# A change to a kernel

A Trainium2 kernel in Tile for eight cores. Each change is traced through the code before it is run; then its result is given, and at the end why.

## The inputs

From the reference program:

~~~python
kernel_name = 'mk_recurrent_d1_jaxref_r4_e6720c'
~~~

The reference program's inputs, by name, type and shape, before any split over the cores:

~~~text
L0_attn_x: bfloat16 [1, 2048, 512]
L0_attn_W_DQ: bfloat16 [128, 512]
L0_attn_W_UQ: bfloat16 [2048, 128]
L0_attn_W_QR: bfloat16 [1024, 128]
L0_attn_W_DKV: bfloat16 [128, 512]
L0_attn_W_UK: bfloat16 [2048, 128]
L0_attn_W_UV: bfloat16 [2048, 128]
L0_attn_W_KR: bfloat16 [64, 512]
L0_attn_W_O: bfloat16 [512, 2048]
L0_ffn_weight: bfloat16 [512, 512]
L0_ffn_lora_A: bfloat16 [8, 16, 512]
L0_ffn_lora_B: bfloat16 [8, 512, 16]
L0_ffn_router_w: bfloat16 [8, 512]
~~~

## The kernel

This version passes the check below.

~~~python
import math
import ml_dtypes
import numpy as np
import concourse.bass as bass
import concourse.tile as tile
from concourse import mybir
BF = mybir.dt.bfloat16
F32 = mybir.dt.float32
ALU = mybir.AluOpType
ACT = mybir.ActivationFunctionType
ENG = mybir.EngineType
GROUP = [list(range(8))]
D = 512
H = 16
NQ = 256
SCALE = 1.0 / math.sqrt(192.0)
CLIP = 80.0
PIECES = ((3, 0), (2, 0), (1, 0), (0, 1), (0, 0))
LIMITS = (math.exp(60.0), 1.0e5)
HI = math.exp(CLIP * SCALE)
LO = math.exp(-CLIP * SCALE)
def input_shard_spec():
    eight = ("core_a", "core_b", "hbm")
    return {
        "L0_attn_W_UQ": (eight, None),
        "L0_attn_W_UK": (eight, None),
        "L0_attn_W_QR": (eight, None),
        "L0_attn_W_UV": (eight, None),
        "L0_attn_W_O": (None, eight),
        "L0_ffn_weight": (eight, None),
    }
def _consts():
    bf = ml_dtypes.bfloat16
    ident = np.eye(128)
    p = np.zeros((64, 64))
    prot = np.zeros((64, 64))
    for j in range(32):
        p[2 * j, j] = 1
        p[2 * j + 1, 32 + j] = 1
        prot[2 * j + 1, j] = -1
        prot[2 * j, 32 + j] = 1
    perm2 = np.zeros((128, 256))
    for b in range(2):
        perm2[64 * b : 64 * b + 64, 64 * b : 64 * b + 64] = p
        perm2[64 * b : 64 * b + 64, 128 + 64 * b : 128 + 64 * b + 64] = prot
    permk = np.zeros((128, 128))
    permk[:64] = np.concatenate([p, prot], axis=1)
    fold = np.tile(np.eye(64), (2, 2))
    cb = np.concatenate([ident, perm2, permk, fold], axis=1).astype(bf)
    inv = 10000.0 ** (-np.arange(0, 64, 2, dtype=np.float32) / 64)
    f = inv[np.arange(128) % 32]
    cfk = np.zeros((8, 128, 256), np.float32)
    cfq = np.zeros((8, 128, 512), np.float32)
    cm = np.zeros((8, 128, 16), np.float32)
    for r in range(8):
        ang = (8 * np.arange(NQ) + r).astype(np.float32)[None, :] * f[:, None]
        cfq[r, :, :256] = np.cos(ang)
        cfq[r, :, 256:] = np.sin(ang)
        ang = (256 * r + np.arange(NQ)).astype(np.float32)[None, :] * f[:64, None]
        cfk[r] = np.concatenate([np.cos(ang), np.sin(ang)], axis=0)
        cm[r] = HI * ((8 * np.arange(16)[None, :] + r) >= np.arange(128)[:, None])
    return cb, cfk, cfq.astype(bf), cm.astype(bf)
def kernel(tc: tile.TileContext, ins: dict, outs: list) -> None:
    nc = tc.nc
    out = outs[0]
    a = {k.replace("L0_", ""): v[:] for k, v in ins.items()}
    cb_np, cfk_np, cfq_np, cm_np = _consts()
    cb_d = nc.inline_tensor(cb_np, name="cbt")
    cfk_d = nc.inline_tensor(cfk_np, name="cfkt")
    cfq_d = nc.inline_tensor(cfq_np, name="cfqt")
    cm_d = nc.inline_tensor(cm_np, name="cmt")
    pid = nc.sync.partition_id()
    with (
        tc.sbuf_pool(name="w", bufs=1) as w,
        tc.sbuf_pool(name="work", bufs=2) as wk,
        tc.psum_pool(name="ps", bufs=2) as ps,
    ):
        wall = w.tile([128, 8, 512], BF, name="wall")
        kc = w.tile([128, 8, NQ], BF, name="kc")
        kr = w.tile([128, 8, NQ], BF, name="kr")
        cn = w.tile([128, 8, NQ], BF, name="cn")
        wfall = w.tile([128, 8, 4, 64], BF, name="wfall")
        bm = w.tile([128, 8, 2, D], BF, name="bm")
        ytiles = [w.tile([128, 8, D], BF, name=f"yall{i}") for i in range(2)]
        ylast = w.tile([128, 8, D], BF, name="ylast")
        rows = lambda t0, t1: (t0[0:64], t0[64:128], t1[0:64], t1[64:96], t1[96:128])
        yall, ysafe = rows(*ytiles), rows(wall, ylast)
        flags = w.tile([16, 8, 32], BF, name="flags")
        with (
            tc.collective(
                replica_groups=GROUP,
                shared_outs=[t[:] for t in (wall, kc, kr, cn, wfall, bm, flags, *ytiles, ylast)],
                sems=17,
            ) as cc,
        ):
            sems = iter(cc.sems)
            yall, ysafe = (dict(zip(PIECES, y)) for y in (yall, ysafe))
            with tc.manual_schedule(engines={ENG.PE, ENG.Activation, ENG.DVE, ENG.Pool, ENG.SP}):
                flag, with_maxima = body(
                    tc, nc, cc, sems, a, out, w, wk, ps, pid,
                    (cb_d, cfk_d, cfq_d, cm_d), (wall, kc, kr, cn, wfall, bm, flags, yall, ysafe),
                )
            unsafe = nc.values_load(flag, min_val=0, max_val=1)
            with tc.If(unsafe != 0, preferred_fallthrough_block=False):
                with_maxima()
def body(tc, nc, cc, sems, a, out, w, wk, ps, pid, consts, shared):
    cb_d, cfk_d, cfq_d, cm_d = consts
    wall, kc, kr, cn, wfall, bm, flags, yall, ysafe = shared
    def send(dst, src, pattern, **sizes):
        sem = next(sems)
        inc = cc.remote_dma_broadcast_einops(dst, src, remote_sem=sem, repeat=pattern, sizes=sizes or None)
        return lambda: cc.wait_inc(sem, inc, acquire=[dst])
    def load(eng, shape, name, src, dtype=BF):
        t = w.tile(shape, dtype, name=name)
        eng.dma_start(out=t[:], in_=src)
        return t
    def mine(src):
        return src[bass.ds(pid, 1)][0]
    heads = lambda ap: ap.rearrange("(h p) c -> p h c", p=128)
    x = a["attn_x"][0]
    cb = load(nc.scalar, [128, 640], "cb", cb_d[:])
    wkr = load(nc.sync, [64, D], "wkr", a["attn_W_KR"])
    wuq = load(nc.scalar, [128, 2, 128], "wuq", heads(a["attn_W_UQ"]))
    wuk = load(nc.scalar, [128, 2, 128], "wuk", heads(a["attn_W_UK"]))
    wqr = load(nc.scalar, [128, 128], "wqr", a["attn_W_QR"])
    xk = w.tile([128, 2, D], BF, name="xk")
    xkv = x.rearrange("(r b p) d -> r b p d", b=2, r=8)
    for b in range(2):
        nc.sync.dma_start(out=xk[:, b, :], in_=xkv[bass.ds(pid, 1), b][0])
    xq = w.tile([128, 2, D], BF, name="xq")
    xqv = x.rearrange("(b p r) d -> r b p d", b=2, r=8)
    nc.sync.dma_start(out=xq[:, 1, :], in_=xqv[bass.ds(pid, 1), 1][0])
    wdkv = load(nc.sync, [128, D], "wdkv", a["attn_W_DKV"])
    cfk = load(nc.sync, [128, 256], "cfk", mine(cfk_d), F32)
    wdq = load(nc.sync, [128, D], "wdq", a["attn_W_DQ"])
    cfq = load(nc.sync, [128, 512], "cfq", mine(cfq_d))
    cm = load(nc.sync, [128, 16], "cm", mine(cm_d))
    nc.scalar.preload_act_table_set("natural_log_exp_and_others")
    ident = cb[:, 0:128]
    perm2 = cb[:, 128:384]
    permk = cb[0:64, 384:512]
    fold = cb[:, 512:640]
    ones = w.tile([128, 128], BF, name="ones")
    nc.gpsimd.memset(ones[:], 1.0)
    eps = w.tile([128, 1], F32, name="eps")
    nc.vector.memset(eps[:], 1e-5)
    def bank(dt=F32, tag="S"):
        return ps.tile([128, 512 if dt == F32 else 1024], dt, tag=tag, name=tag, bufs=dict(S=4, O=2, M=2)[tag])
    def small(dt=F32):
        return bank(dt)
    def misc(dt=F32):
        return bank(dt, "M")
    zero = w.tile([128, 256], BF, name="zero")
    nc.vector.memset(zero[:], 0.0)
    def warm(n):
        t = bank(tag="O")
        for _ in range(n):
            nc.tensor.matmul(t[:, 0:256], zero[:, 0:128], zero[:], start=True, stop=True)
    warm(12)
    flat = lambda t: t.rearrange("p a b -> p (a b)")
    wkrT = w.tile([128, 4, 128], BF, name="wkrT")
    t = small()
    for k in range(4):
        nc.tensor.matmul(
            t[:, 128 * k : 128 * k + 128], wkr[:, 128 * k : 128 * k + 128], permk, start=True, stop=True
        )
    nc.scalar.copy(out=flat(wkrT[:]), in_=t[:])
    wme = w.tile([128, 512], BF, name="wme")
    twme = small()
    for u in range(2):
        nc.tensor.matmul(
            twme[:, 128 * u : 128 * u + 128], wuq[:, u, :], wuk[:, u, :], start=True, stop=True
        )
    nc.tensor.matmul(twme[:, 256:512], wqr[:], perm2, start=True, stop=True)
    nc.scalar.copy(out=wme[:], in_=twme[:])
    got_w = send(wall[:], wme[:], "R p f -> S p R f")
    warm(4)
    wdkvT = w.tile([128, 4, 128], BF, name="wdkvT")
    tdkv = misc(BF)
    for k in range(4):
        nc.tensor.transpose(tdkv[:, 128 * k : 128 * k + 128], wdkv[:, 128 * k : 128 * k + 128], ident)
    class Norm:
        def __init__(self, xt, name):
            self.x = xt
            self.st = w.tile([128, 2, 6], F32, name="st" + name)
            self.mv = w.tile([128, 2, 2], F32, name="mv" + name)
            self.rs = w.tile([128, 2], F32, name="rs" + name)
            self.xn = w.tile([128, 2, D], BF, name="xn" + name)
            self.xT = w.tile([128, 4, NQ], BF, name="xT" + name)
        def stats(self, b):
            nc.vector.bn_stats(out=self.st[:, b, :], in_=self.x[:, b, :])
        def aggr(self, *bs):
            for b in bs:
                nc.vector.bn_aggr(out=self.mv[:, b, :], in_=self.st[:, b, :])
        def rstd(self, bs):
            nc.scalar.activation(out=self.rs[:, bs], in_=self.mv[:, bs, 1], func=ACT.Ln, bias=eps[:])
            nc.scalar.activation(out=self.rs[:, bs], in_=self.rs[:, bs], func=ACT.Exp, scale=-0.5)
        def apply(self, *bs):
            for b in bs:
                nc.vector.tensor_scalar(
                    self.xn[:, b, :], self.x[:, b, :], self.mv[:, b, 0:1], self.rs[:, b : b + 1],
                    ALU.subtract, ALU.mult,
                )
        def transpose(self, b, copy, t):
            for k in range(4):
                nc.tensor.transpose(
                    t[:, 128 * k : 128 * k + 128], self.xn[:, b, 128 * k : 128 * k + 128], ident
                )
            copy(
                out=self.xT[:, :, 128 * b : 128 * b + 128],
                in_=t[:, 0:512].rearrange("p (a b) -> p a b", a=4),
            )
    nk, nq = Norm(xk, "k"), Norm(xq, "q")
    for b in range(2):
        nk.stats(b)
        nk.aggr(b)
        nk.rstd(slice(b, b + 1))
    nc.scalar.copy(out=flat(wdkvT[:]), in_=tdkv[:, 0:512])
    warm(1)
    nk.apply(0, 1)
    nk.transpose(0, nc.vector.tensor_copy, small(BF))
    nk.transpose(1, nc.scalar.copy, small(BF))
    nq.stats(1)
    nq.aggr(1)
    nq.rstd(slice(1, 2))
    nq.apply(1)
    wdqT = w.tile([128, 4, 128], BF, name="wdqT")
    tdq = misc(BF)
    for k in range(4):
        nc.tensor.transpose(tdq[:, 128 * k : 128 * k + 128], wdq[:, 128 * k : 128 * k + 128], ident)
    warm(1)
    kc_me = w.tile([128, NQ], BF, name="kc_me")
    kr_me = w.tile([128, NQ], BF, name="kr_me")
    cn_me = w.tile([128, NQ], BF, name="cn_me")
    t = small()
    for k in range(4):
        nc.tensor.matmul(t[:, 0:NQ], wdkvT[:, k, :], nk.xT[:, k, :], start=k == 0, stop=k == 3)
    nc.scalar.copy(out=kc_me[:], in_=t[:, 0:NQ])
    got_kc = send(kc[:], kc_me[:], "R p f -> S p R f")
    t = small()
    for k in range(4):
        nc.tensor.matmul(t[:, 0:NQ], wkrT[:, k, :], nk.xT[:, k, :], start=k == 0, stop=k == 3)
    parts = wk.tile([128, NQ], BF, name="parts")
    nc.vector.tensor_tensor(parts[:], t[:, 0:NQ], cfk[:], ALU.mult)
    nc.scalar.copy(out=flat(wdqT[:]), in_=tdq[:, 0:512])
    nq.transpose(1, nc.vector.tensor_copy, small(BF))
    t = small()
    nc.tensor.matmul(t[:, 0:NQ], fold, parts[:], start=True, stop=True)
    nc.scalar.copy(out=kr_me[:], in_=t[:, 0:NQ])
    got_kr = send(kr[:], kr_me[:], "R p f -> S p R f")
    first_late = cc.last_trigger
    t = small(BF)
    for b in range(2):
        nc.tensor.transpose(t[:, 128 * b : 128 * b + 128], kc_me[:, 128 * b : 128 * b + 128], ident)
    nc.scalar.copy(out=cn_me[:], in_=t[:, 0:256])
    got_cn = send(cn[:], cn_me[:], "R p f -> S p R f")
    def follow(dma):
        tc.add_manual_dep(
            dma.ins, first_late.ins.name,
            mybir.DependencyInfo(mybir.DependencyClass.Sync, mybir.DependencyReason.DATA),
            reason="after the keys",
        )
    follow(nc.sync.dma_start(out=xq[:, 0, :], in_=xqv[bass.ds(pid, 1), 0][0]))
    wf = w.tile([64, D], BF, name="wf")
    follow(nc.sync.dma_start(out=wf[:], in_=a["ffn_weight"]))
    la = load(nc.sync, [128, D], "la", a["ffn_lora_A"].rearrange("e r d -> (e r) d"))
    rw = load(nc.sync, [8, D], "rw", a["ffn_router_w"])
    wo = load(nc.sync, [128, 4, 256], "wo", a["attn_W_O"].rearrange("(t p) c -> p t c", p=128))
    wuv = load(nc.sync, [128, 2, 128], "wuv", heads(a["attn_W_UV"]))
    lb = w.tile([128, 4, 8, 16], BF, name="lb")
    for k in range(4):
        nc.sync.dma_start(
            out=lb[:, k],
            in_=a["ffn_lora_B"][:, 128 * k : 128 * k + 128, :].rearrange("e p r -> p e r"),
        )
    xe = w.tile([128, 4, 256], BF, name="xe")
    xev = x.rearrange("(c q r) (h e) -> r h q c e", c=4, r=8, h=2)
    for h in range(2):
        nc.sync.dma_start(out=xe[64 * h : 64 * h + 64], in_=xev[bass.ds(pid, 1), h][0])
    xs = w.tile([128, 2, 128], BF, name="xs")
    xsv = x[0:512].rearrange("(v q r) (h e) -> r h q v e", v=2, r=8, h=4)
    for h in range(4):
        nc.sync.dma_start(out=xs[32 * h : 32 * h + 32], in_=xsv[bass.ds(pid, 1), h][0])
    xqT = nq.xT
    cq = w.tile([128, NQ], BF, name="cq")
    def q_latent(b, t):
        for k in range(4):
            nc.tensor.matmul(
                t[:, 0:128], wdqT[:, k, :], xqT[:, k, 128 * b : 128 * b + 128], start=k == 0, stop=k == 3
            )
        nc.vector.tensor_copy(out=cq[:, 128 * b : 128 * b + 128], in_=t[:, 0:128])
    q_latent(1, small())
    got_w()
    qc = w.tile([128, H, NQ], BF, name="qc")
    qr = w.tile([128, 8, NQ], BF, name="qr")
    def q_content(c, g, tile_=misc):
        cols = slice(64 * c, 64 * c + 64)
        t = tile_()
        for u in range(8):
            nc.tensor.matmul(
                t[:, 64 * u : 64 * u + 64], wall[:, u, 128 * g : 128 * g + 128], cq[:, cols],
                start=True, stop=True,
            )
        yield
        (nc.vector.tensor_copy if c < 2 or g and c < 3 else nc.scalar.copy)(
            out=qc[:, 8 * g : 8 * g + 8, cols], in_=t[:].rearrange("p (h q) -> p h q", q=64)
        )
    def q_rope(c, g, tile_=misc):
        cols = slice(64 * c, 64 * c + 64)
        t = tile_()[:].rearrange("p (v u q) -> p v u q", v=2, u=4)
        for v in range(2):
            for u in range(4):
                nc.tensor.matmul(
                    t[:, v, u], wall[:, 4 * g + u, 256 + 128 * v : 384 + 128 * v], cq[:, cols],
                    start=True, stop=True,
                )
        yield
        parts = wk.tile([128, 2, 4, 64], BF, name="qparts")
        for v in range(2):
            nc.vector.tensor_tensor(
                parts[:, v], t[:, v],
                cfq[:, 256 * v + 64 * c : 256 * v + 64 * c + 64].unsqueeze(1).to_broadcast([128, 4, 64]),
                ALU.mult,
            )
        nc.vector.tensor_tensor(qr[:, 4 * g : 4 * g + 4, cols], parts[:, 0], parts[:, 1], ALU.add)
    def q_turn():
        nq.stats(0)
        nq.aggr(0)
        yield
        nq.rstd(slice(0, 1))
        yield
        nq.apply(0)
        yield
    def q_late():
        nq.transpose(0, nc.vector.tensor_copy, misc(BF))
        yield
    def q_late2():
        q_latent(0, misc())
        yield
    def run(*tasks):
        for t in tasks:
            next(t)
        for t in tasks:
            next(t, None)
    for g in range(2):
        run(q_rope(3, g, lambda: bank(tag="O")), q_content(3, g, small))
    state = {}
    def share_ffn():
        wf_me = w.tile([128, 4, 64], BF, name="wf_me")
        t = misc(BF)
        for k in range(4):
            nc.tensor.transpose(
                t[:, 64 * k : 64 * k + 64], wf[:, 128 * k : 128 * k + 128], ident[0:64, 0:64]
            )
        yield
        nc.vector.tensor_copy(out=flat(wf_me[:]), in_=t[:, 0:256])
        state["wf"] = send(wfall[:], wf_me[:], "R p k f -> S p R k f")
    woT = w.tile([128, 2, D], BF, name="woT")
    b_me = w.tile([128, 2, D], BF, name="b_me")
    def turn_wo(u):
        t = misc(BF)
        for k in range(4):
            nc.tensor.transpose(t[:, 128 * k : 128 * k + 128], wo[:, k, 128 * u : 128 * u + 128], ident)
        yield
        nc.vector.tensor_copy(out=woT[:, u, :], in_=t[:, 0:512])
    def absorb_vo(u):
        t = misc()
        nc.tensor.matmul(t[:], wuv[:, u, :], woT[:, u, :], start=True, stop=True)
        yield
        nc.scalar.copy(out=b_me[:, u, :], in_=t[:])
        if u == 1:
            state["bm"] = send(bm[:], b_me[:], "R p v f -> S p R v f")
    laT = w.tile([128, 4, 136], BF, name="laT")
    lbT = w.tile([128, D], BF, name="lbT")
    axT = w.tile([128, 2, 128], BF, name="axT")
    gate = w.tile([128, 4, 256], F32, name="gate")
    def turn_a():
        t = misc(BF)
        for k in range(4):
            nc.tensor.transpose(t[:, 136 * k : 136 * k + 128], la[:, 128 * k : 128 * k + 128], ident)
            nc.tensor.transpose(
                t[:, 136 * k + 128 : 136 * k + 136], rw[:, 128 * k : 128 * k + 128], ident[0:8, 0:8]
            )
        yield
        nc.vector.tensor_copy(out=flat(laT[:]), in_=t[:, 0:544])
    def turn_b():
        t = misc(BF)
        for u in range(4):
            nc.tensor.transpose(
                t[:, 128 * u : 128 * u + 128], lb[:, u].rearrange("p e r -> p (e r)"), ident
            )
        yield
        nc.vector.tensor_copy(out=lbT[:], in_=t[:, 0:512])
    ax = w.tile([128, 2, 8, 16], BF, name="ax")
    def route():
        t = misc()[:, 0:272].rearrange("p (b f) -> p b f", b=2)
        for b in range(2):
            for k in range(4):
                nc.tensor.matmul(
                    t[:, b], xqT[:, k, 128 * b : 128 * b + 128], laT[:, k, :], start=k == 0, stop=k == 3
                )
        yield
        lg = wk.tile([128, 2, 8], F32, name="lg")
        nc.vector.tensor_copy(out=lg[:], in_=t[:, :, 128:136])
        axu = wk.tile([128, 2, 128], F32, name="axu")
        nc.scalar.copy(out=axu[:], in_=t[:, :, 0:128])
        top = wk.tile([128, 2, 8], F32, name="top")
        for b in range(2):
            nc.vector.max(out=top[:, b], in_=lg[:, b])
        dl = wk.tile([128, 2, 8], F32, name="dl")
        nc.vector.tensor_tensor(dl[:], lg[:], top[:, :, 0:1].to_broadcast([128, 2, 8]), ALU.subtract)
        pr = wk.tile([128, 2, 8], F32, name="pr")
        nc.scalar.activation(out=pr[:], in_=dl[:], func=ACT.Exp)
        two = wk.tile([128, 2, 8], F32, name="two")
        nc.vector.memset(two[:, :, 2:8], -3.0e38)
        nc.vector.tensor_copy(out=two[:, :, 0:2], in_=top[:, :, 0:2])
        rest = wk.tile([128, 2, 8], F32, name="rest")
        for b in range(2):
            nc.vector.match_replace(
                out=rest[:, b], in_to_replace=two[:, b], in_values=lg[:, b], imm_value=-3.0e38
            )
        keep = wk.tile([128, 2, 8], F32, name="keep")
        nc.vector.tensor_tensor(keep[:], lg[:], rest[:], ALU.not_equal)
        yield
        wd = wk.tile([128, 2, 8], F32, name="wd")
        nc.vector.tensor_tensor(wd[:], pr[:], keep[:], ALU.mult)
        sm = wk.tile([128, 2], F32, name="sm")
        nc.vector.reduce_sum(out=sm[:], in_=wd[:], axis=mybir.AxisListType.X)
        rc = wk.tile([128, 2], F32, name="rc")
        nc.vector.reciprocal(out=rc[:], in_=sm[:])
        for b in range(2):
            nc.vector.tensor_scalar(wd[:, b], wd[:, b], rc[:, b : b + 1], 2.0, ALU.mult, ALU.mult)
        for b in range(2):
            nc.vector.tensor_tensor(
                ax[:, b], axu[:, b].rearrange("p (e r) -> p e r", e=8),
                wd[:, b].unsqueeze(2).to_broadcast([128, 8, 16]), ALU.mult,
            )
    def route_end():
        t = misc(BF)
        for b in range(2):
            nc.tensor.transpose(
                t[:, 128 * b : 128 * b + 128], ax[:, b].rearrange("p e r -> p (e r)"), ident
            )
        yield
        nc.vector.tensor_copy(out=flat(axT[:]), in_=t[:, 0:256])
    def gate_of(b):
        if b == 1:
            state["wf"]()
        z = misc()
        for u in range(2):
            c = 2 * b + u
            if c:
                groups = [[(slice(64 * c, 64 * c + 64), 256 * u, 256, 64 * h, h) for h in range(2)]]
            else:
                groups = [
                    [(slice(32 * v, 32 * v + 32), 128 * v, 128, 32 * h, h) for h in range(4)] for v in range(2)
                ]
            for parts, k in [(parts, k) for parts in groups for k in range(5)]:
                for q, col, n, p, h in parts:
                    o = z[p : p + q.stop - q.start, col : col + n]
                    if k < 4:
                        rhs = wfall[:, n // 64 * h : n // 64 * h + n // 64, k, :]
                        nc.tensor.matmul(o, xqT[:, k, q], rhs, start=k == 0, stop=False)
                    else:
                        nc.tensor.matmul(
                            o, axT[:, b, q.start - 128 * b : q.stop - 128 * b], lbT[:, n * h : n * h + n],
                            start=False, stop=True,
                        )
        yield
        zc = wk.tile([128, 512], F32, name="zc")
        sg = wk.tile([128, 512], F32, name="sgate")
        nc.vector.tensor_scalar(zc[:], z[:], -80.0, None, ALU.max)
        yield
        nc.scalar.activation(out=sg[:], in_=zc[:], func=ACT.Exp, scale=-1.0)
        yield
        nc.scalar.activation(out=sg[:], in_=sg[:], func=ACT.Ln, bias=1.0)
        yield
        nc.scalar.activation(out=sg[:], in_=sg[:], func=ACT.Exp, scale=-1.0)
        nc.gpsimd.tensor_tensor(
            gate[:, 2 * b : 2 * b + 2, :], zc[:].rearrange("p (a b) -> p a b", a=2),
            sg[:].rearrange("p (a b) -> p a b", a=2), ALU.mult,
        )
    lo, hi = slice(0, 64), slice(64, 128)
    def blk(tile_, j, rows):
        return tile_[rows, j // 2, 128 * (j % 2) : 128 * (j % 2) + 128]
    def width(c, j):
        return 64 - 16 * max(0, j - 4 * c)
    def scores(pair):
        tiles = []
        for c, j in pair:
            wd = width(c, j)
            q = slice(64 * c + 64 - wd, 64 * c + 64)
            s = [bank(), bank()]
            for g in range(2):
                nc.tensor.matmul(
                    s[g][:, 0 : 8 * wd], blk(kc, j, slice(0, 128)), qc[:, 8 * g : 8 * g + 8, q],
                    start=True, stop=False,
                )
            tiles.append((c, j, wd, q, s))
        for c, j, wd, q, s in tiles:
            for g, rows in enumerate((lo, hi)):
                nc.tensor.matmul(
                    s[g][:, 0 : 8 * wd], blk(kr, j, rows), qr[rows, :, q], start=False, stop=True
                )
        return tiles
    def exps(c, j, wd, q, s):
        pt = wk.tile([128, 1024], BF, name="pt", bufs=6)
        for g in range(2):
            nc.scalar.activation(
                out=pt[:, 8 * wd * g : 8 * wd * g + 8 * wd], in_=s[g][:, 0 : 8 * wd], func=ACT.Exp, scale=SCALE
            )
        return pt
    def clip(p3, diagonal):
        if diagonal:
            nc.vector.scalar_tensor_tensor(
                out=p3[:, :, 0:16], in0=p3[:, :, 0:16], scalar=LO,
                in1=cm[:].unsqueeze(1).to_broadcast([128, p3.shape[1], 16]), op0=ALU.max, op1=ALU.min,
            )
            p3 = p3[:, :, 16:]
        if p3.shape[2]:
            nc.vector.tensor_scalar(p3, p3, HI, LO, ALU.min, ALU.max)
    def soft(c, j, wd, pt):
        p3 = pt[:, 0 : 16 * wd].rearrange("p (h q) -> p h q", h=H)
        clip(p3, j >= 4 * c)
        odd = j % 2
        key = ("acc", c, odd)
        if j < 2:
            state[key] = p3
        elif j < 4:
            first, state[key] = state[key], wk.tile([128, H, 64], BF, name=f"acc{odd}")
            (nc.gpsimd if odd else nc.vector).tensor_tensor(state[key][:], first, p3, ALU.add)
        else:
            acc = state[key][:, :, 64 - wd :]
            (nc.gpsimd if odd and j < 4 * c + 3 else nc.vector).tensor_tensor(acc, acc, p3, ALU.add)
        return p3
    def half_blocks(v):
        return [[(0, 32), (1, 32)], [(2, 32), (3, 16)]] if v else [[(0, 32), (1, 16)]]
    def half_scores(v):
        banks = []
        for blocks in half_blocks(v):
            pair = [bank(), bank()]
            for j, wd in blocks:
                q = slice(32 * v + 32 - wd, 32 * v + 32)
                for g in range(2):
                    o = pair[g][:, 256 * (j % 2) : 256 * (j % 2) + 8 * wd]
                    nc.tensor.matmul(
                        o, blk(kc, j, slice(0, 128)), qc[:, 8 * g : 8 * g + 8, q],
                        start=(j, wd) == blocks[0], stop=False,
                    )
            banks.append((blocks, pair))
        for blocks, pair in banks:
            for j, wd in blocks:
                q = slice(32 * v + 32 - wd, 32 * v + 32)
                for g, rows in enumerate((lo, hi)):
                    o = pair[g][:, 256 * (j % 2) : 256 * (j % 2) + 8 * wd]
                    nc.tensor.matmul(o, blk(kr, j, rows), qr[rows, :, q], start=False, stop=(j, wd) == blocks[1])
        return banks
    def half_soft(v, banks):
        out_ = []
        for blocks, pair in banks:
            pt = wk.tile([128, 2, 512], BF, name="pth", bufs=4)
            n = 256 + 8 * blocks[1][1]
            for g in range(2):
                nc.scalar.activation(out=pt[:, g, 0:n], in_=pair[g][:, 0:n], func=ACT.Exp, scale=SCALE)
            for j, wd in blocks:
                ps_ = []
                for g in range(2):
                    p3 = pt[:, g, 256 * (j % 2) : 256 * (j % 2) + 8 * wd].rearrange("p (h q) -> p h q", h=8)
                    clip(p3, j >= 2 * v)
                    ps_.append(p3)
                out_.append((j, wd, ps_))
        return out_
    def half_values(v, probs_):
        o = bank(tag="O")[:].rearrange("p (h q) -> p h q", q=32)
        l = misc()[:].rearrange("p (h q) -> p h q", q=32)
        n = len(probs_)
        for dst, sums in ((l, True), (o, False)):
            for g in range(2):
                for i, (j, wd, ps_) in enumerate(probs_):
                    nc.tensor.matmul(
                        dst[:, 8 * g : 8 * g + 8, 32 - wd :], ones[:] if sums else blk(cn, j, slice(0, 128)),
                        ps_[g], start=i == 0, stop=i == n - 1,
                    )
        return o, l
    def half_normalise(v, o, l):
        oT = wk.tile([128, H, 32], BF, name="oTh")
        rl = wk.tile([128, 512], F32, name="rl")[:].rearrange("p (h q) -> p h q", q=32)
        steps = [invert(rl[:, hs], l[:, hs]) for hs in (slice(0, 8), slice(8, 16))]
        for _ in range(2):
            for step in steps:
                next(step, None)
        for g in range(2):
            hs = slice(8 * g, 8 * g + 8)
            nc.vector.tensor_tensor(oT[:, hs], o[:, hs], rl[:, hs], ALU.mult)
        return oT
    def store(dst, y, row, parts):
        send(dst, y[:], "R (h p) f -> S p R (h f)", h=parts)()
        n = dst.shape[0]
        half = n // 2 if row == 512 else n
        put(dst[0:half], row)
        if waiting:
            put(*waiting.pop())
        if half < n:
            waiting.append((dst[half:n], row + 8 * half))
    waiting = []
    def put(src, row):
        n = 8 * src.shape[0]
        nc.sync.dma_start(out=out[0][row : row + n].rearrange("(q r) d -> q r d", r=8), in_=src)
    def half_project(v, oT, ys=yall):
        t = misc()
        for u in range(H):
            for h in range(4):
                nc.tensor.matmul(
                    t[32 * h : 32 * h + 32, 0:128], oT[:, u, :],
                    bm[:, u % 8, u // 8, 128 * h : 128 * h + 128], start=u == 0, stop=u == H - 1,
                )
        sg = wk.tile([128, 128], F32, name="sgh")
        nc.vector.tensor_tensor(sg[:], t[:, 0:128], gate[:, 0, 128 * v : 128 * v + 128], ALU.mult)
        y = wk.tile([128, 128], BF, name="yh")
        nc.vector.tensor_tensor(y[:], sg[:], xs[:, v, :], ALU.add)
        store(ys[0, v], y, 256 * v, 4)
    def values(c, j, p3):
        wd = width(c, j)
        if j == 0:
            state["o", c] = [
                bank(tag="O")[:].rearrange("p (h q) -> p h q", q=64) for _ in range(2)
            ]
        first, last = j == 0, j == 4 * c + 3
        o0, o1 = (o[:, :, 64 - wd :] for o in state["o", c])
        for g, o in enumerate((o0, o1)):
            nc.tensor.matmul(
                o, blk(cn, j, slice(0, 128)), p3[:, 8 * g : 8 * g + 8, :], start=first, stop=last
            )
    def release(c):
        osb = state["osb", c] = wk.tile([128, H, 64], F32, name="osb", bufs=1)
        for g in range(2):
            (nc.vector.tensor_copy if g else nc.scalar.copy)(out=osb[:, 8 * g : 8 * g + 8, :], in_=state["o", c][g])
    watch = w.tile([128, 2, 10], F32, name="watch")
    nc.vector.memset(watch[:], 0.0)
    turns = iter(range(10))
    def invert(dst, src):
        i = next(turns)
        nc.scalar.activation(out=dst, in_=src, func=ACT.Ln, accum_out=watch[:, 1, i : i + 1])
        yield
        nc.scalar.activation(out=dst, in_=dst, func=ACT.Exp, scale=-1.0, accum_out=watch[:, 0, i : i + 1])
    def combine(c):
        acc = state["acc", c, 0]
        nc.vector.tensor_tensor(acc[:], acc[:], state["acc", c, 1][:], ALU.add)
        state["oT", c] = wk.tile([128, H, 64], BF, name="oT", bufs=3)
    def normalise(c, g):
        hs = slice(8 * g, 8 * g + 8)
        l = misc()
        nc.tensor.matmul(
            l[:], ones[:], state["acc", c, 0][:, hs].rearrange("p h q -> p (h q)"), start=True, stop=True
        )
        yield
        rl = wk.tile([128, 512], F32, name="rl")
        for _ in invert(rl[:], l[:]):
            pass
        yield
        src = state["osb", c][:, hs] if ("osb", c) in state else state["o", c][g]
        nc.vector.tensor_tensor(
            state["oT", c][:, hs], src, rl[:].rearrange("p (h q) -> p h q", q=64), ALU.mult
        )
    def project(c, ys=yall):
        if c == 3 and ys is yall:
            state["bm"]()
        oT = state["oT", c]
        t = misc()
        for u in range(H):
            for h in range(2):
                nc.tensor.matmul(
                    t[64 * h : 64 * h + 64, 0:256], oT[:, u, :],
                    bm[:, u % 8, u // 8, 256 * h : 256 * h + 256], start=u == 0, stop=u == H - 1,
                )
        yield
        sg = wk.tile([128, 256], F32, name="sg")
        nc.vector.tensor_tensor(sg[:], t[:, 0:256], gate[:, c, :], ALU.mult)
        y = wk.tile([128, 256], BF, name="y")
        nc.vector.tensor_tensor(y[:], sg[:], xe[:, c, :], ALU.add)
        store(ys[c, 0], y, 512 * c, 2)
    def with_maxima():
        never = w.tile([128, 16], F32, name="never")
        nc.vector.tensor_scalar(never[:], cm[:], 0.0, -1.0e30, ALU.is_equal, ALU.mult)
        def clipped(c, j, g):
            wd = width(c, j)
            q = slice(64 * c + 64 - wd, 64 * c + 64)
            rows = (lo, hi)[g]
            s = bank()
            o = s[:, 0 : 8 * wd]
            nc.tensor.matmul(
                o, blk(kc, j, slice(0, 128)), qc[:, 8 * g : 8 * g + 8, q], start=True, stop=False
            )
            nc.tensor.matmul(o, blk(kr, j, rows), qr[rows, :, q], start=False, stop=True)
            sc = wk.tile([128, 512], F32, name="zc")[:].rearrange("p (h q) -> p h q", h=8)
            nc.vector.tensor_scalar(
                sc[:, :, 64 - wd :], o.rearrange("p (h q) -> p h q", h=8), CLIP, -CLIP, ALU.min, ALU.max
            )
            if j >= 4 * c:
                d = sc[:, :, 64 - wd : 80 - wd]
                nc.vector.tensor_tensor(d, d, never[:].unsqueeze(1).to_broadcast([128, 8, 16]), ALU.add)
            return sc[:, :, 64 - wd :], wd
        for c in (3, 2, 1, 0):
            oT = state["oT", c] = wk.tile([128, H, 64], BF, name="oT", bufs=3)
            for g in range(2):
                hs = slice(8 * g, 8 * g + 8)
                top = wk.tile([128, 2, 4, 64], BF, name="qparts")[:].rearrange("p v u q -> p (v u) q")
                nc.vector.memset(top, -1.0e30)
                for j in range(4 * c + 4):
                    sc, wd = clipped(c, j, g)
                    nc.vector.tensor_tensor(top[:, :, 64 - wd :], top[:, :, 64 - wd :], sc, ALU.max)
                t = misc(BF)
                for k in range(4):
                    nc.tensor.transpose(
                        t[:, 128 * k : 128 * k + 128], flat(top)[:, 128 * k : 128 * k + 128], ident
                    )
                rows = wk.tile([128, 4], F32, name="rowmax")
                nc.vector.reduce_max(
                    out=rows[:], in_=t[:, 0:512].rearrange("p (k n) -> p k n", k=4), axis=mybir.AxisListType.X
                )
                rep = wk.tile([128, 2, 512], BF, name="pth", bufs=4)[:, 0].rearrange("p (k n) -> p k n", k=4)
                nc.vector.tensor_copy(out=rep, in_=rows[:].unsqueeze(2).to_broadcast([128, 4, 128]))
                t = misc()
                for k in range(4):
                    nc.tensor.matmul(t[:, 128 * k : 128 * k + 128], rep[:, k, :], ident, start=True, stop=True)
                m = wk.tile([128, 512], F32, name="sgate")[:].rearrange("p (h q) -> p h q", h=8)
                nc.vector.tensor_copy(out=flat(m), in_=t[:])
                o = bank(tag="O")[:].rearrange("p (h q) -> p h q", q=64)
                l = misc()[:].rearrange("p (h q) -> p h q", q=64)
                for j in range(4 * c + 4):
                    sc, wd = clipped(c, j, g)
                    nc.vector.tensor_tensor(sc, sc, m[:, :, 64 - wd :], ALU.subtract)
                    p = wk.tile([128, 2, 512], BF, name="pth", bufs=4)[:, 0].rearrange("p (h q) -> p h q", h=8)
                    nc.scalar.activation(out=p[:, :, 64 - wd :], in_=sc, func=ACT.Exp, scale=SCALE)
                    for dst, lhs in ((o, blk(cn, j, slice(0, 128))), (l, ones[:])):
                        nc.tensor.matmul(
                            dst[:, :, 64 - wd :], lhs, p[:, :, 64 - wd :], start=j == 0, stop=j == 4 * c + 3
                        )
                rl = wk.tile([128, 512], F32, name="rl")[:].rearrange("p (h q) -> p h q", h=8)
                nc.scalar.activation(out=rl, in_=l, func=ACT.Ln)
                nc.scalar.activation(out=rl, in_=rl, func=ACT.Exp, scale=-1.0)
                nc.vector.tensor_tensor(oT[:, hs], o, rl, ALU.mult)
            if c:
                for _ in project(c, ysafe):
                    pass
            else:
                for v in (1, 0):
                    half_project(v, oT[:, :, 32 * v : 32 * v + 32], ysafe)
    got_kc()
    got_kr()
    got_cn()
    order = (3, 2, 1)
    pairs = [((c, j), (c, j + 1)) for c in order for j in range(0, 4 * c + 4, 2)]
    first_of = {c: next(i for i, p in enumerate(pairs) if p[0][0] == c) for c in order}
    n = len(pairs)
    work = [
        q_content(2, 0), q_rope(2, 0),
        q_content(2, 1), q_rope(2, 1),
        None, None,
        q_turn(), share_ffn(),
        turn_wo(0), turn_a(),
        turn_wo(1), q_late(),
        q_late2(), route(),
        absorb_vo(0), turn_b(),
        absorb_vo(1), q_rope(1, 0),
        route_end(), normalise(3, 0),
        normalise(3, 1), q_rope(1, 1),
        gate_of(1), q_content(1, 0),
        q_content(1, 1), gate_of(0),
        q_rope(0, 0), q_content(0, 0),
        q_content(0, 1), None,
        q_rope(0, 1), normalise(2, 0),
        normalise(2, 1), project(3),
        None, None,
    ]
    open_ = ([], [])
    def go_on(side):
        for t in reversed(list(open_[side])):
            if next(t, "end") == "end":
                open_[side].remove(t)
    def start_task(side):
        task = work.pop(0)
        if task is not None:
            next(task)
            open_[side].append(task)
    probs, done_v = {}, 0
    def values_until(m):
        nonlocal done_v
        while done_v < m:
            c, j = pairs[done_v][0]
            for u, p3 in zip(pairs[done_v], probs.pop(done_v)):
                values(*u, p3)
            done_v += 1
            if j == 4 * c + 2 and c > 1:
                release(c)
    for b in range(n):
        c = pairs[b][0][0]
        go_on(1)
        t0, t1 = scores(pairs[b])
        start_task(0)
        pt0 = exps(*t0)
        p0 = soft(*t0[:3], pt0)
        pt1 = exps(*t1)
        p1 = soft(*t1[:3], pt1)
        go_on(0)
        probs[b] = (p0, p1)
        values_until(b)
        if c < 3 and b == first_of[c]:
            combine(c + 1)
        start_task(1)
    def finish(*tasks):
        for t in tasks:
            for _ in t:
                pass
    assert not work
    finish(*open_[0], *open_[1])
    s1 = half_scores(1)
    values_until(n)
    pr2 = project(2)
    next(pr2)
    combine(1)
    e0, e1 = (normalise(1, g) for g in range(2))
    next(e0)
    p1 = half_soft(1, s1)
    finish(pr2)
    next(e0)
    s0 = half_scores(0)
    next(e1)
    next(e1)
    finish(e0, e1)
    ol1 = half_values(1, p1)
    p0 = half_soft(0, s0)
    t1 = half_normalise(1, *ol1)
    pr1 = project(1)
    next(pr1)
    ol0 = half_values(0, p0)
    finish(pr1)
    t0 = half_normalise(0, *ol0)
    far = w.tile([128, 2], F32, name="far")
    nc.vector.reduce_max(out=far[:], in_=watch[:], axis=mybir.AxisListType.X)
    flag_me = w.tile([16, 32], BF, name="flag_me")
    for i, limit in enumerate(LIMITS):
        nc.vector.tensor_scalar(
            flag_me[:, 16 * i : 16 * i + 16], far[0:16, i : i + 1].to_broadcast([16, 16]), limit, None, ALU.is_gt
        )
    got_flags = send(flags[:], flag_me[:], "R p f -> S p R f")
    half_project(1, t1)
    half_project(0, t0)
    got_flags()
    flag = w.tile([1, 1], mybir.dt.int32, name="flag")
    anyone = w.tile([1, 1], F32, name="anyone")
    nc.vector.reduce_max(out=anyone[:], in_=flags[0:1], axis=mybir.AxisListType.XY)
    nc.vector.tensor_copy(out=flag[:], in_=anyone[:])
    return flag[0:1, 0:1], with_maxima
~~~

## The check

Each version is built for the chip and then run in the instruction-level simulator with its race detector on. The run must end, and the outputs must be finite and agree with the reference within bounds. A version can fail by a data race, a semaphore race, a deadlock, NaN or inf, wrong values, a read of memory that it has not written, or a refusal by the build. The simulator fills memory that was never written with NaN and refuses most reads of bytes that still belong to an earlier tile. Tile gives a tile its slot at its first write; tiles of one tag take their slots in the order in which the code first writes them, while other ready work may be reordered; a deadlock over slots is found when the kernel is built. The race detector takes semaphore waits and drains, with what follows from them, as order. Queue order serves between TensorE's matmuls and transposes, except in the row-tile case below; on another engine it does not order a compute instruction's write after an earlier compute instruction's read, whatever the distance. It also counts as data races, when nothing orders them, two engines on one PSUM bank and 32-partition quadrant, reads included; two matmuls from different row tiles of one tiling mode into one bank and quadrant; and two Pool instructions in which different Q7 cores both read or both write the same 16 partitions, the cores being counted from each operand's start partition. A wait on an engine's compute instruction covers its earlier compute instructions. Most reads of SBUF or PSUM bytes last written under another tensor's name are refused, padding included.

## Change 1, to the kernel above

~~~diff
--- before.py
+++ after.py
@@ -485,25 +485,39 @@
         return tile_[rows, j // 2, 128 * (j % 2) : 128 * (j % 2) + 128]
     def width(c, j):
         return 64 - 16 * max(0, j - 4 * c)
-    def scores(pair):
+    crossing = mybir.DependencyInfo(mybir.DependencyClass.Sync, mybir.DependencyReason.DATA)
+    def crossed(turn, dsts, weights, data, before=None, **flags_):
+        done = []
+        for rows, g in ((lo, turn), (hi, 1 - turn)):
+            mm = nc.tensor.matmul(dsts[g], weights[rows], data[g][rows], **flags_)
+            for other in before or ():
+                tc.add_manual_dep(mm.ins, other.ins.name, crossing, reason="the other rows' sums")
+            done.append(mm)
+        return done
+    def scores(pair, narrow):
         tiles = []
-        for c, j in pair:
+        firsts = []
+        for i, (c, j) in enumerate(pair):
             wd = width(c, j)
             q = slice(64 * c + 64 - wd, 64 * c + 64)
             s = [bank(), bank()]
-            for g in range(2):
-                nc.tensor.matmul(
-                    s[g][:, 0 : 8 * wd], blk(kc, j, slice(0, 128)), qc[:, 8 * g : 8 * g + 8, q],
-                    start=True, stop=False,
-                )
-            tiles.append((c, j, wd, q, s))
-        for c, j, wd, q, s in tiles:
-            for g, rows in enumerate((lo, hi)):
-                nc.tensor.matmul(
-                    s[g][:, 0 : 8 * wd], blk(kr, j, rows), qr[rows, :, q], start=False, stop=True
-                )
+            dsts = [s[g][:, 0 : 8 * wd] for g in range(2)]
+            data = [qc[:, 8 * g : 8 * g + 8, q] for g in range(2)]
+            tiles.append((c, j, wd, q, s, dsts, data))
+            if narrow:
+                firsts.append(crossed(1, dsts, blk(kc, j, slice(0, 128)), data, start=True, stop=False))
+            else:
+                for g in range(2):
+                    nc.tensor.matmul(dsts[g], blk(kc, j, slice(0, 128)), data[g], start=True, stop=False)
+                start_task(i)
+        if narrow:
+            for first, (c, j, wd, q, s, dsts, data) in zip(firsts, tiles):
+                crossed(0, dsts, blk(kc, j, slice(0, 128)), data, first, start=False, stop=False)
         return tiles
-    def exps(c, j, wd, q, s):
+    def rope(c, j, wd, q, s, *_):
+        for g, rows in enumerate((lo, hi)):
+            nc.tensor.matmul(s[g][:, 0 : 8 * wd], blk(kr, j, rows), qr[rows, :, q], start=False, stop=True)
+    def exps(c, j, wd, q, s, *_):
         pt = wk.tile([128, 1024], BF, name="pt", bufs=6)
         for g in range(2):
             nc.scalar.activation(
@@ -619,18 +633,30 @@
         y = wk.tile([128, 128], BF, name="yh")
         nc.vector.tensor_tensor(y[:], sg[:], xs[:, v, :], ALU.add)
         store(ys[0, v], y, 256 * v, 4)
-    def values(c, j, p3):
-        wd = width(c, j)
-        if j == 0:
-            state["o", c] = [
-                bank(tag="O")[:].rearrange("p (h q) -> p h q", q=64) for _ in range(2)
-            ]
-        first, last = j == 0, j == 4 * c + 3
-        o0, o1 = (o[:, :, 64 - wd :] for o in state["o", c])
-        for g, o in enumerate((o0, o1)):
-            nc.tensor.matmul(
-                o, blk(cn, j, slice(0, 128)), p3[:, 8 * g : 8 * g + 8, :], start=first, stop=last
-            )
+    def values(pair, probs_):
+        for c, j, dsts, data, flags_ in value_terms(pair, probs_):
+            for g in range(2):
+                nc.tensor.matmul(dsts[g], blk(cn, j, slice(0, 128)), data[g], **flags_)
+    def values_narrow(pair, probs_):
+        terms = value_terms(pair, probs_)
+        done = []
+        for c, j, dsts, data, flags_ in terms:
+            done += crossed(0, dsts, blk(cn, j, slice(0, 128)), data, start=flags_["start"], stop=False)
+        yield
+        for c, j, dsts, data, flags_ in terms:
+            crossed(1, dsts, blk(cn, j, slice(0, 128)), data, done, start=False, stop=flags_["stop"])
+            done = None
+    def value_terms(pair, probs_):
+        terms = []
+        for (c, j), p3 in zip(pair, probs_):
+            wd = width(c, j)
+            if j == 0:
+                state["o", c] = [bank(tag="O")[:].rearrange("p (h q) -> p h q", q=64) for _ in range(2)]
+            terms.append((
+                c, j, [o[:, :, 64 - wd :] for o in state["o", c]],
+                [p3[:, 8 * g : 8 * g + 8, :] for g in range(2)], dict(start=j == 0, stop=j == 4 * c + 3),
+            ))
+        return terms
     def release(c):
         osb = state["osb", c] = wk.tile([128, H, 64], F32, name="osb", bufs=1)
         for g in range(2):
@@ -783,39 +809,55 @@
         if task is not None:
             next(task)
             open_[side].append(task)
+    def finish(*tasks):
+        for t in tasks:
+            for _ in t:
+                pass
     probs, done_v = {}, 0
-    def values_until(m):
+    def values_step(narrow):
         nonlocal done_v
-        while done_v < m:
-            c, j = pairs[done_v][0]
-            for u, p3 in zip(pairs[done_v], probs.pop(done_v)):
-                values(*u, p3)
-            done_v += 1
-            if j == 4 * c + 2 and c > 1:
-                release(c)
+        if done_v not in probs:
+            yield
+            return
+        pair = pairs[done_v]
+        probs_ = probs.pop(done_v)
+        done_v += 1
+        if narrow:
+            yield from values_narrow(pair, probs_)
+        else:
+            yield
+            values(pair, probs_)
+        c, j = pair[0]
+        if j == 4 * c + 2 and c > 1:
+            release(c)
     for b in range(n):
         c = pairs[b][0][0]
         go_on(1)
-        t0, t1 = scores(pairs[b])
-        start_task(0)
+        narrow = b % 2 == 0
+        t0, t1 = scores(pairs[b], narrow)
+        v = values_step(not narrow)
+        rope(*t0)
+        next(v)
+        rope(*t1)
+        if narrow:
+            start_task(0)
+        else:
+            finish(v)
         pt0 = exps(*t0)
         p0 = soft(*t0[:3], pt0)
         pt1 = exps(*t1)
         p1 = soft(*t1[:3], pt1)
         go_on(0)
         probs[b] = (p0, p1)
-        values_until(b)
+        finish(v)
         if c < 3 and b == first_of[c]:
             combine(c + 1)
-        start_task(1)
-    def finish(*tasks):
-        for t in tasks:
-            for _ in t:
-                pass
+        if narrow:
+            start_task(1)
     assert not work
     finish(*open_[0], *open_[1])
     s1 = half_scores(1)
-    values_until(n)
+    finish(values_step(False))
     pr2 = project(2)
     next(pr2)
     combine(1)
~~~

### Trace

1. The hunks in order.
- `scores(pair)` becomes `scores(pair, narrow)`. New `crossed` splits a K=128 product into rows 0-63 and 64-127 and adds PE-to-PE Sync edges. The `kr` products move to `rope`, and `start_task(i)` is called inside wide `scores`. Touched: tag S (4 banks), `kc`, `kr`, `qc`, `qr`.
- `exps` takes extra tuple fields.
- `values` becomes `values` / `values_narrow` / `value_terms`, on tag O (2 banks), `cn` and `pt`.
- `values_until` becomes the generator `values_step`. The main loop alternates `narrow`, and `finish` moves up.
- The tail runs `finish(values_step(False))`.

2. Names. `scores` calls `start_task`, which is defined later in `body`, but the first call to `scores` is in the loop, after that definition. `lo, hi` stand just above `crossed`. The tuples have seven fields; `rope` and `exps` take `*_`, and `soft(*t0[:3], pt0)` takes c, j, wd. `nonlocal done_v` binds the name in `body`. `finish` is defined before its first use. No removed name is still used: `with_maxima` uses `clipped`, not `values`.

3. Operands. `weights[rows]` is [64,128], and `data[g][rows]` is [64, 8, wd] of `qc` or `p3`. Both start at partition 0 or 64, so the row tile is legal. The output is 128 partitions by 8·wd ≤ 512 fp32, one bank. The two halves of K sum to the old product. For `values`, each half covers 64 keys of `cn` block j with the same rows of `p3`, so the sum is again right.

4. Row tiles in narrow `scores`. `crossed(1, ...)` writes lo→s[1], hi→s[0] with `start=True`: different banks, so no collision between the pair. Then `crossed(0, ..., first, start=False)` writes lo→s[0], hi→s[1]. Can hi→s[1] meet the earlier lo→s[1]? Each second matmul gets `tc.add_manual_dep(mm.ins, other.ins.name, crossing, ...)` for both firsts of its own tile, with class Sync. The argument order matches `follow`, where the dependent instruction comes first. The PSUM page of the Trainium skill says different row tiles may not touch one bank at once and that software must synchronise; these edges are that synchronisation. `rope` then writes lo→s[0], hi→s[1], the same row tile as the last write into each bank, and the older write from the other rows was waited for. Closed, provided a Sync edge between two PE instructions yields a wait.

5. Flags there. The first write into each bank has `start=True` and covers all 8·wd columns on all four quadrants; the second adds; `rope` adds with `stop=True`. No other group opens in those banks in between. The first-write order is s1, s0 for each tile; tag S has four slots and each iteration uses four, so a slot waits only for `exps` of the previous iteration, earlier in program order.

6. `values_step` by hand; n = 8+6+4 = 18.
- b=0: done_v=0 is not in `probs`, so it yields and returns.
- b=1: `narrow` False, so `values_step(True)` takes pair 0. `next(v)` runs the first pass after `rope(*t0)`, and `finish(v)` runs the second after `rope(*t1)`.
- b=2: pair 1, wide, issued at `finish(v)` after `soft`.
- b=8: pair 7 wide (j=14), then `release(3)` and `combine(3)`.
- b=9: pair 8 narrow, which opens the O banks of c=2 after the release.
- b=14: pair 13 wide, `release(2)`, `combine(2)`.
- b=17: pair 16 narrow. The tail does pair 17 wide.

So pairs with j=0 (0, 8, 14) are narrow, and every pair holding j=4c+3 (7, 13, 17) is wide.

7. Flags of narrow values. The first pass is `crossed(0, ..., start=flags_["start"], stop=False)`: for j=0, lo→o0 and hi→o1 with start, each in its own bank; term j=1 adds. The second pass is lo→o1, hi→o0 with `start=False`. Width at j=0 is 64, so the full bank is set before narrower columns are added (pair 6: widths 64 and 48). Values come out right.

8. Row tiles in narrow values. The second pass gives `done`, four matmuls, to the first term's two matmuls, then `done = None`. Is the second term uncovered? It writes lo→o1, hi→o0, the same row tiles as the term before it, and the PE stream has already waited past all of the first pass. Closed.

9. Row tiles across iterations. Can hi→o0 of pair 0 (second pass, b=1) meet lo→o0 of pair 2 (first pass, b=3)? Pair 2's `p3` comes from DVE after ACT's `exps`, which waited on `rope` at b=2, later on the PE queue than b=1's second pass; a wait covers earlier instructions. Ordered by semaphores. Does wide pair 1 at b=2 meet b=1's second pass? Narrow `scores` at b=2 itself contains PE waits on firsts issued after that pass, so it is covered too. For pair 17 after pair 16, K=128 follows K=64, which is another tiling mode, and queue order serves. The S banks are separated by `exps` between uses.

10. Tasks moved earlier in odd b. Side 1 now starts inside `scores` instead of at the end. Most producers are checked.
- b=3 `share_ffn`: `wf` is loaded by a tracked DMA.
- b=5 `q_late`: `q_turn` did stats at b=3, rstd at b=3's `go_on(0)`, apply at b=4's. Written before the transpose.
- b=7 `turn_b`: reads `lb` only.
- b=9 `route_end`: `ax` is finished by `go_on(1)` at b=8. `normalise(3,0)`: `combine(3)` ran at b=8.
- b=11 `gate_of(1)`: `state["wf"]` set at b=4, `axT` at b=9, `lbT` at b=8. `q_content(1,0)`: `cq` from b=6.
- b=15 `normalise(2,0)`: `combine(2)` and `osb` from b=14.

All 36 entries of `work` are popped in the old order, so `assert not work` holds.

11. Tag M, two slots, when both tasks start together.
- b=1: two writes; the tiles of b=0 were read at b=0's `go_on(0)` and b=1's `go_on(1)`.
- b=5: `turn_wo(1)` and `q_late`; `turn_wo(0)` was read at b=4, `turn_a` at the start of b=5.
- b=7: `route`'s tile is read at the start of b=7, before `absorb_vo(0)` and `turn_b`.
- b=9: the `q_rope(1,0)` tile is read first.
- b=11: the `q_rope(1,1)` tile is read first.
- b=13: `gate_of(0)`'s `z` is read by `zc` at the start of b=13.
- b=15: pair 14's `q_content(0,1)` was read at b=14.

Never more than two are open, so every slot wait points to an earlier line: no cycle.

12. Other rings. `pt` (6): values come no later than before, so the live tiles do not grow. `osb` (bufs=1): `normalise(3,·)` ends at b=11, before `release(2)` at b=14. `oT` is unchanged. `qc` for c=1 is complete at b=12, needed at b=14; for c=0 the last part is written by b=15. The ten `invert` calls are unchanged.

13. Weighing. Riskiest is the second pass in `scores` and `values_narrow`, crossing row tiles into one bank. It is closed by `tc.add_manual_dep(mm.ins, other.ins.name, crossing, ...)`. How the builder treats a Sync edge within one engine is not in the printed lines; were it dropped, the outcome would be a PSUM race. The rest closes, so a pass is forecast.

Verdict before the run: it passes the check (chance of passing: 77 in 100).

### Result

The version failed with a data race.

~~~text
concourse.bass_interp.WorkerRaceCondition: Worker process crashed during simulation: 1 (exit code 1), 3 (exit code 1), 4 (exit code 1), 5 (exit code 1), 7 (exit code 1), 8 (exit code 1)
Worker 1 raised bass_rust.PsumBankConflict: PSUM bank conflict (core 0): PE WRITE(S_363) and the earlier PE WRITE(S_363) both use PSUM bank 5, partitions 0-31, and nothing orders them: the earlier instruction is PE instruction #188 and engine PE is only synchronized with PE instructions through #184. PSUM collision: two Tensor Engine matmuls from different row tiles (stationary operands at SBUF partitions 64 and 0, tiling mode 64x128) write the same PSUM bank quadrant (partitions 0-127 and 0-127) without ordering. The PE array runs different row tiles of one tiling mode concurrently; on trn2 t [cut]
Prior Instruction I-366 :  PE Matmult out=[dt.float32@S_363_set:[[512, 128], [1, 512]]] in=[dt.bfloat16@qc_303_set+262336:[[4096, 64], [256, 8], [1, 64]], dt.bfloat16@kc_106_set+131072:[[2048, 64], [1, 128]]] start_tensor_calc=True stop_tensor_calc=False tile_size=(64, 128) tile_position=(64, 0) ldweights=False  layer=timed_kernel
Current Instruction I-371 :  PE Matmult out=[dt.float32@S_363_set:[[512, 128], [1, 512]]] in=[dt.bfloat16@qc_303_set+192:[[4096, 64], [256, 8], [1, 64]], dt.bfloat16@kc_106_set:[[2048, 64], [1, 128]]] start_tensor_calc=False stop_tensor_calc=False tile_size=(64, 128) tile_position=(0, 0) ldweights=False  layer=timed_kernel
Prior Instruction Traceback:
File "kernel.py", line 99, in kernel
flag, with_maxima = body(
File "kernel.py", line 837, in body
t0, t1 = scores(pairs[b], narrow)
File "kernel.py", line 508, in scores
firsts.append(crossed(1, dsts, blk(kc, j, slice(0, 128)), data, start=True, stop=False))
~~~

## Trying a fix

The message, whose tail is cut, names bank 5. I-366, PE #188, is `crossed(1, ...)` writing `s[0]` from rows 64-127 with `start=True`. I-371 is `crossed(0, ...)` writing the same S_363 from rows 0-63. PE is synchronized only through #184, so the `tc.add_manual_dep` edge from PE to PE gave no effective wait; likely Tile takes queue order as enough between two matmuls. Queue order does not serve across row tiles of one tiling mode in one bank and quadrant. The line at fault is that edge in `crossed`. `values_narrow` has the same slip between its passes on `o0` and `o1`. A repair can supply a semaphore path from the first pass to the second, or a drain between them. Each bank needs both row halves, so reordering destinations cannot remove the crossing. An instruction on another engine, between the passes, gives two cross-engine edges.

~~~diff
--- before.py
+++ after.py
@@ -487,4 +487,12 @@
         return 64 - 16 * max(0, j - 4 * c)
     crossing = mybir.DependencyInfo(mybir.DependencyClass.Sync, mybir.DependencyReason.DATA)
+    hop = w.tile([1, 18], F32, name="hop")
+    hops = iter(range(18))
+    def across(done):
+        i = next(hops)
+        mid = nc.scalar.copy(out=hop[:, i : i + 1], in_=eps[0:1])
+        for other in done:
+            tc.add_manual_dep(mid.ins, other.ins.name, crossing, reason="the first pass")
+        return [mid]
     def crossed(turn, dsts, weights, data, before=None, **flags_):
         done = []
@@ -506,5 +514,5 @@
             tiles.append((c, j, wd, q, s, dsts, data))
             if narrow:
-                firsts.append(crossed(1, dsts, blk(kc, j, slice(0, 128)), data, start=True, stop=False))
+                firsts += crossed(1, dsts, blk(kc, j, slice(0, 128)), data, start=True, stop=False)
             else:
                 for g in range(2):
@@ -512,6 +520,8 @@
                 start_task(i)
         if narrow:
-            for first, (c, j, wd, q, s, dsts, data) in zip(firsts, tiles):
-                crossed(0, dsts, blk(kc, j, slice(0, 128)), data, first, start=False, stop=False)
+            before = across(firsts)
+            for c, j, wd, q, s, dsts, data in tiles:
+                crossed(0, dsts, blk(kc, j, slice(0, 128)), data, before, start=False, stop=False)
+                before = None
         return tiles
     def rope(c, j, wd, q, s, *_):
@@ -643,4 +653,5 @@
         for c, j, dsts, data, flags_ in terms:
             done += crossed(0, dsts, blk(cn, j, slice(0, 128)), data, start=flags_["start"], stop=False)
+        done = across(done)
         yield
         for c, j, dsts, data, flags_ in terms:
~~~

The ScalarE copy waits for the whole first pass, and the second pass waits for the copy, so PE becomes synchronized past the opposite row tile in both places. Nine narrow `scores` and nine `values_narrow` calls use exactly 18 columns. Every new wait points to earlier code, so no cycle arises. The risks are that manual edges around a copy behave unlike those in `follow`, or that a task moved by the change hides a second fault. A pass is likelier. Chance of passing: 80 in 100.

The patched version passed the check.

The pass confirms that a round trip through ScalarE orders the two passes; the patched version was not run on a chip. It cures the fault and keeps both narrow paths. One copy per narrow `scores` also makes the first tile's second pass wait for the other tile's firsts, and it sits in ScalarE's queue. The hunk in `values_narrow` was not tested alone, so it is not proven necessary.

## Why change 1 failed

The deciding rule is in the check and in the PSUM page of the Trainium skill: different row tiles of one tiling mode run concurrently, and queue order does not separate their writes to one bank and quadrant. The order between them has to come from a semaphore wait or a drain that is really emitted. That the builder draws no wait for a Sync edge between two matmuls is likely; the message shows only its effect.

Before the change these `kc` and `cn` products used all 128 rows. In `scores` the K=64 products on `kr` gave each bank one row tile, so no accumulation there received both row tiles of one mode and queue order was enough.

A chip would be harmed too: the PSUM page measures error 1004 for such writes at four or more columns.

The trace in hindsight. Step 4 listed both writes of the reported pair, asked the question for its twin in `s[1]`, and then closed it: "these edges are that synchronisation", "provided a Sync edge between two PE instructions yields a wait". The proviso was never tested, and step 13 left it as the riskiest point while forecasting a pass. Step 4 took only the argument order from `follow`; there an SP DMA depends on the `first_late` trigger of a collective, so it gives no evidence about two PE instructions. The check grants PE queue order except across row tiles of one tiling mode in one bank and quadrant; that made a PE-to-PE edge the thing to doubt.

Step 4's clause on `rope`, "the older write from the other rows was waited for", falls with those edges. Step 8 relied on the same edges: "the PE stream has already waited past all of the first pass" was unsupported. Step 9 is partly false too: "`scores` at b=2 itself contains PE waits" rested on them, though wide pair 1 needs no such wait: its K=128 products run in another tiling mode than the K=64 pass before them, and there queue order serves. The message does not concern the values passes; whether they alone would conflict was not run.

To carry over. When a change splits one PSUM accumulation over two row tiles, check that the order between their writes comes from a semaphore wait or a drain that really is emitted; a manual dependency from one TensorE instruction to another did not give one here, and a round trip through another engine did.
